# A change to a kernel

A Trainium2 kernel in raw Bass. Each change is traced through the code before it is run; then its result is given, and at the end why.

## The inputs

From the reference program:

~~~python
kernel_name = 'mk_conv_attn_hybrid_d2_conv_nchw512_r4_289ad9'
~~~

The reference program's inputs, by name, type and shape:

~~~text
x: float32 [16, 128, 16, 16]
L0_conv_Wq: float32 [16, 128]
L0_conv_bq: float32 [16]
L0_conv_Wk: float32 [16, 128]
L0_conv_bk: float32 [16]
L0_conv_Wv: float32 [128, 128]
L0_conv_bv: float32 [128]
L0_conv_gamma: float32 [1]
L1_attn_Wq: float32 [128, 128]
L1_attn_Wk: float32 [128, 128]
L1_attn_Wv: float32 [128, 128]
L1_attn_Wo: float32 [128, 128]
L1_ffn_router_w: float32 [128, 8]
L1_ffn_router_b: float32 [8]
L1_ffn_w1: float32 [8, 128, 256]
L1_ffn_b1: float32 [8, 256]
L1_ffn_wg: float32 [8, 256, 256]
L1_ffn_bg: float32 [8, 256]
L1_ffn_wv: float32 [8, 256, 256]
L1_ffn_bv: float32 [8, 256]
L1_ffn_w2: float32 [8, 256, 128]
L1_ffn_b2: float32 [8, 128]
~~~

## The kernel

This version passes the check below. Parts that the changes do not touch are left out, as marked.

~~~python
from contextlib import ExitStack
import concourse.bass as bass
import numpy as np
from concourse import mybir
F32 = mybir.dt.float32
F32R = mybir.dt.float32r
BF16 = mybir.dt.bfloat16
U32 = mybir.dt.uint32
I32 = mybir.dt.int32
ALU = mybir.AluOpType
ACT = mybir.ActivationFunctionType
AX = mybir.AxisListType
B = 16
C = 128
N = 256
P = 128
TPB = N // P
NT = B * TPB
TOK = B * N
KD = 16
H = 8
HD = 16
E = 8
TOP = 2
FF = 256
# ... lines 26 to 30 left out
QROWS = STACK + 3
# ... lines 32 to 39 left out
LANES = 12
# ... lines 41 to 43 left out
RAMP = 4
LAST_GROUP = RAMP + 1
# ... lines 46 to 49 left out
LATER_COLS = (("lower", P), ("awq", C), ("awk", C), ("awv", C), ("awo", 2 * C), ("rw", E), ("rb", E),
# ... lines 51 to 54 left out
def need(eng, sem, items, per=1, cap=None):
    v = items * per
    if isinstance(v, int):
        if cap is not None:
            v = min(v, cap * per)
        if v <= 0:
            return
    eng.wait_ge(sem, v)
def done(eng, sem, images, per=1, extra=0):
    v = images * per + extra
    if isinstance(v, int):
        v = min(v, B * per)
        if v <= 0:
            return
    eng.wait_ge(sem, v)
# ... lines 70 to 91 left out
def live(b):
    return not isinstance(b, int) or 0 <= b < B
def within(j):
    return not isinstance(j, int) or 0 <= j < ST
def pick(t, i, n=1):
    return t[:, bass.ds(i, n), :].rearrange("p a n -> p (a n)")
def front(b):
    return RAMP <= b < B
def steps(eng, step, last, first=RAMP - 1):
# ... lines 101 to 122 left out
def hybrid_block(nc, x, cols, w1_t, b1, wg, bg, wv, bv2, w2, b2, pad, out):
    ctx = ExitStack()
    with ctx:
# ... lines 126 to 133 left out
        A = sb("A", [P, E, 2 * FF])
# ... lines 135 to 167 left out
        vaug = [sb(f"vaug{p}", [P, TPB, H, 32]) for p in range(2)]
        mneg = [sb(f"mneg{p}", [P, H, TPB]) for p in range(2)]
        mrest = [sb(f"mrest{p}", [P, H * TPB]) for p in range(2)]
        mparts = [sb(f"mparts{p}", [P, 3, H * TPB], BF16) for p in range(2)]
        mrow = [sb(f"mrow{p}", [3 * H * TPB, P], BF16) for p in range(2)]
# ... lines 173 to 175 left out
        ao = [sb(f"ao{p}", [P, 2, N]) for p in range(2)]
# ... lines 177 to 218 left out
        qst = sb("qst", [P, RING, H * N], BF16)
        kst = sb("kst", [P, RING, H * N], BF16)
        vring = sb("vring", [P, RING, TPB * C])
        prob = sb("prob", [P, H, TPB, N])
        MX = [ps(f"MX{i}", [P, 2, N]) for i in range(2)]
        EX = [ps(f"EX{i}", [P, 2, N]) for i in range(2)]
        PV = ps("PV", [P, 2, N])
        W = [ps(f"W{i}", [P, 512]) for i in range(3)]
# ... lines 227 to 237 left out
        awo = col["awo"].rearrange("p (g c) -> p g c", g=2)
# ... lines 239 to 261 left out
        fold_w = [wgv[:], Ae_both[:], gT_both[:].rearrange("p q k n -> p q (k n)"),
                  xt_more[:].rearrange("p l k c -> p (l k c)")[:, 0:4 * FF].rearrange("p (k n) -> p k n", k=FF // P)]
        fold_w += [X[:, 4 * i:4 * i + 4, :].rearrange("p (k h) n -> p k (h n)", k=FF // P) for i in range(E - 4)]
        fold_1 = [w1s[:]] + [v[:] for v in ys] + [v[:] for v in yb] + [xT[0][:].rearrange("p (k c) -> p k c", c=C)]
# ... lines 266 to 272 left out
        banks = [t[:].rearrange("p a n -> p (a n)") for t in (*MX, *EX)] + [
            PV[:].rearrange("p a n -> p (a n)"), W[0][:], W[1][:], W[2][:]]
        gate_b = [t[:] for t in EX]
        val_b = [PV[:], W[0][:].rearrange("p (a n) -> p a n", a=2)]
        y_b = [W[1 + p][:, 0:2 * C].rearrange("p (k c) -> p k c", c=C) for p in range(2)]
        fin = [t[:].rearrange("p r n -> p (r n)").bitcast(F32)[:, 0:B // 2 * N].rearrange("p (b n) -> p b n", n=N)
               for t in (qst, kst)]
        names = """one_ld x_ld0 x_ld1 x_ld2 x_ld3 warm_ok f_ld c_ld z_pool z_dve g_bn g_ag g_sq g_m2 g_mm g_all g_sqm g_var
            g_eps g_rstd g_shift idb_ok xn_ok xs_ok kv_mm kv_ok q_mm q_ok vk_mm vk_ok out_mm x1_ok
            t1_mm T_ok bn1 agg1 nm1_ok ve1_ok rs1_ok nb1_ok tn1_ok t2_mm xnT_ok qk_mm hi_ok rest_ok
            mid_ok lo_ok v_mm v_ok vaug_ok parts_st stack_ld mx_mm mx_ok mp0 mr0 mp1 mp2 mT_mm mT_ok
            mrow_ld ex_mm ex_ok pv_mm oT_ok rden_ok onrm_ok ao_ok wo_mm t2_ok bn2 agg2 nm2_ok ve2_ok
            rs2_ok nb2_ok tn2_ok t3_mm x2T_ok rt_mm lg_ok z_cum ones_ok w_ld fold_ld0 fold_ld1 fold_ld2 fold_ld3 fold_ld4 fold_ld5 fold_ld6 fold_ld7 bgv_ld bgvT_mm bgvT_ok
            fold_mm A_ok fbias_mm brow_ok browT_mm bias_ok route lexp_ok rank_mm copy_ok tag_ok gate_ok
# ... lines 287 to 301 left out
        def _(sp):
# ... lines 303 to 305 left out
            def load_expert(e):
# ... lines 307 to 309 left out
                sp.dma_start(fold_1[e], w1_t[e].rearrange("(k f) d -> f k d", f=P)).then_inc(s[f"fold_ld{e}"], 16)
                for n, w in enumerate((wg, wv)):
                    sp.dma_start(fold_w[e][:, :, n * FF:(n + 1) * FF], w[e].rearrange("(k f) n -> f k n", f=P)
# ... lines 313 to 315 left out
            sp.dma_start(kst[STACK:QROWS, :, :].rearrange("p r n -> p (r n)").bitcast(F32),
                         pad[PADS].rearrange("p c -> (p c)")[0:(QROWS - STACK) * RING * H * N // 2].rearrange(
# ... lines 318 to 320 left out
            def step(t, p):
                b, q = t - 4, p
                if live(b):
                    ring = b % RING if isinstance(b, int) else sp.snap(b % RING)
                    done(sp, s["mT_ok"], b + 1)
                    for part in range(3):
                        d = qst[STACK + part:STACK + part + 1, bass.ds(ring, 1), :]
                        sp.dma_start(d.rearrange("p o (r t) -> p (o r) t", t=P),
                                     mrow[q][part * H * TPB:(part + 1) * H * TPB, :]
                                     ).then_inc(s["mrow_ld"], 16)
                b = t - 2
                if live(b):
                    ring = b % RING if isinstance(b, int) else sp.snap(b % RING)
                    done_after(sp, (s["x_ld0"], 16), (s["parts_st"], b + 1, 16),
                               (s["ex_mm"], b - RING + 1, H))
                    src = scr[bass.ds(b, 1)].rearrange("o a (d h) t -> (o a d) h t", h=H)
                    for dst, runs in ((qst, ((0, 3), (0, 2), (0, 1))), (kst, ((3, 6), (4, 6), (5, 6)))):
                        row = 0
                        for lo, hi in runs:
                            n = (hi - lo) * HD
                            sp.dma_start(dst[row:row + n, bass.ds(ring, 1), :].rearrange("p o (h t) -> p (o h) t", h=H),
# ... lines 342 to 353 left out
                if t == RAMP + 1:
# ... lines 355 to 358 left out
                if t == RAMP + 4:
                    sp.dma_start(b2s[:], b2.partition_broadcast(P)).then_inc(s["b2_ld"], 16)
                if t == RAMP + 6:
# ... lines 362 to 364 left out
                if t == RAMP:
# ... lines 366 to 375 left out
            sp.wait_ge(s["ao_ok"], B)
# ... lines 377 to 401 left out
        def _(pool):
# ... lines 403 to 431 left out
            def step(t, p):
                o = 1 - p
                b, q = t - 5, o
                if live(b):
                    done(pool, s["rden_ok"], b + 1)
                    done(pool, s["ao_ok"], b - 1)
# ... lines 438 to 447 left out
                if live(b):
                    m = mneg[q][:].rearrange("p h k -> p (h k)")
                    done_after(pool, met, (s["mx_ok"], b + 1, H), (s["mT_mm"], b - 1))
# ... lines 451 to 490 left out
        def _(act):
# ... lines 492 to 494 left out
            def head_exp(b, h):
                done(act, s["ex_mm"], b, H, h + 1)
                done(act, s["pv_mm"], b - 1, 2, h // 4 + 1)
                act.activation(prob[:, h, :, :], EX[h % 2][:], ACT.Exp, scale=SCALE).then_inc(s["ex_ok"], 1)
            def norm_x(b, p):
# ... lines 500 to 503 left out
                act.activation(xn[p][:], pick(X, b), ACT.Identity, scale=grstd[:, bass.ds(b, 1)],
                               bias=gshift[:, bass.ds(b, 1)]).then_inc(s["xn_ok"], 1)
            def norm_plus_x(b, p):
                done(act, s["x1_ok"], b - 1)
                act.activation(xs[p][:], pick(X, b), ACT.Identity, scale=grstd1[:, bass.ds(b, 1)],
                               bias=gshift[:, bass.ds(b, 1)]).then_inc(s["xs_ok"], 1)
            def layer_norm(b, q, rs, nb, tn, nb_ok, tn_ok, used):
                done_after(act, (s["c_ld"], 16), (s[nb_ok], b + 1), (s[used], b - 1))
                for k in range(TPB):
                    act.activation(tn[:, k, :], pick(T, TPB * b + k), ACT.Identity, scale=rs[q][:, k:k + 1],
# ... lines 514 to 516 left out
            def normed_columns(b, q):
                done(act, s["t2_mm"], b + 1)
                done(act, s["v_mm"], b - 1)
                act.copy(xnT[q][:], W[0][:, 0:N]).then_inc(s["xnT_ok"], 1)
            def vk_columns(b, q):
                done(act, s["vk_mm"], b + 1)
                done(act, s["out_mm"], b - 1)
                act.activation(vkz[q][0:KD, :], W[1][0:KD, 0:C], ACT.Copy,
                               scale=gamma_c).then_inc(s["vk_ok"], 1)
            def query(b, q, bank):
                done(act, s["q_mm"], b + 1)
                act.activation(qz[q][0:KD, :], bank, ACT.Identity, bias=bq_c).then_inc(s["q_ok"], 1)
            def rows_of_t(b):
                done(act, s["t1_mm"], b + 1)
                act.copy(pick(T, TPB * b, TPB), W[2][:, 0:N]).then_inc(s["T_ok"], 1)
            def hi_parts(b, q):
                done(act, s["qk_mm"], b + 1)
                done(act, s["parts_st"], b - 1, 16)
                act.copy(part(parts[q], 0), halves(W[0])).then_inc(s["hi_ok"], 1)
            def mid_parts(b, q):
                done(act, s["rest_ok"], b + 1)
                act.copy(part(parts[q], 1), halves(rest[q])).then_inc(s["mid_ok"], 1)
            def values(b, bank):
                done(act, s["v_mm"], b + 1)
                done(act, s["vaug_ok"], b - RING + 1)
                act.copy(pick(vring, b % RING), bank).then_inc(s["v_ok"], 1)
# ... lines 543 to 561 stand in the diff
                    vk_columns(t, p)
                b, q = t - 6, p
                if live(b):
                    done(act, s["t3_mm"], b + 1)
                    done(act, s["rt_mm"], b - 1)
                    act.copy(x2T[q][:], W[2][:, 0:N]).then_inc(s["x2T_ok"], 1)
                if live(t - 1):
                    hi_parts(t - 1, o)
                if front(t):
                    query(t, p, W[2][0:KD, 0:N])
                if t < RAMP:
                    norm_x(t + 1, o)
                    norm_plus_x(t + 1, o)
                b, q = t - 6, p
                if live(b):
                    done(act, s["tn2_ok"], b + 1, TPB)
                    act.copy(rows[q][:, 1, :, 0:C], rows[q][:, 0, :, 0:C]).then_inc(s["copy_ok"], 1)
                    act.copy(rows[q][:, :, :, C + 1].bitcast(U32), tgt[:, :, bass.ds(TPB * b, TPB)]).then_inc(s["tag_ok"], 1)
                if live(t - 1):
                    mid_parts(t - 1, o)
                b, q = t - 4, p
                if live(b):
                    done(act, s["v_ok"], b + 1)
                    done(act, s["pv_mm"], b - 1, 2)
# ... lines 586 to 602 stand in the diff
                    rows_of_t(t)
                if e:
                    head_exp(t - 4, 3)
                    head_exp(t - 4, 4)
                if e:
                    head_exp(t - 4, 5)
                if t >= RAMP and live(t + 1):
                    norm_x(t + 1, o)
                if e:
                    head_exp(t - 4, 6)
                if e:
                    head_exp(t - 4, 7)
                if t >= RAMP and live(t + 1):
                    norm_plus_x(t + 1, o)
                b, q = t - 3, o
                if live(b):
                    done(act, s["mT_mm"], b + 1)
# ... lines 620 to 628 stand in the diff
            norm_plus_x(0, 0)
            spare_q, spare_v = EX[0][0:KD, 0, :], PV[:, 0, :]
            query(0, 0, spare_q)
            vk_columns(0, 0)
            rows_of_t(0)
            norm_x(1, 1)
            first_norm(0, 0)
            normed_columns(0, 0)
            query(1, 1, spare_q)
            vk_columns(1, 1)
            norm_plus_x(1, 1)
            hi_parts(0, 0)
            norm_x(2, 0)
            rows_of_t(1)
            mid_parts(0, 0)
            values(0, spare_v)
            norm_plus_x(2, 0)
            query(2, 0, spare_q)
            vk_columns(2, 0)
            norm_x(3, 1)
            rows_of_t(2)
            norm_plus_x(3, 1)
            first_norm(1, 1)
            query(3, 1, spare_q)
            normed_columns(1, 1)
            vk_columns(3, 1)
            hi_parts(1, 1)
            rows_of_t(3)
            mid_parts(1, 1)
# ... lines 658 to 663 stand in the diff
            act.wait_ge(s["fold_mm"], E)
            act.wait_ge(s["fbias_mm"], E)
            act.wait_ge(s["bias_ok"], 2)
            for j in range(-2, ST + 1):
                i, q = j + 2, j % 2
                if within(i):
                    need(act, s["xT_mm"], i + 1)
                    need(act, s["val_mm"], i - 1)
                    act.copy(xT[q][:], MX[q][:, 0, :]).then_inc(s["xT_ok"], 1)
                i, q = j, j % 2
                if within(i):
                    e = expert_of(act, words, i)
                    need(act, s["gT_ok"], i - 1, 2)
                    act.wait_ge(s["gate_mm"], i + 1)
                    for k in range(2):
                        act.activation(sg[q][:, k, :], gate_b[q][:, k, :], ACT.Silu,
                                       bias=bias[:, bass.ds(e, 1), k:k + 1].rearrange("p o n -> p (o n)")
                                       ).then_inc(s["sg_ok"], 1)
                i, q = j - 1, (j - 1) % 2
                if within(i):
                    if i >= 4:
                        act.wait_ge(s[f"res_st{i % 4}"], 32 * (i // 4))
                    act.wait_ge(s["yb_ok"], i + 1)
                    for k in range(2):
                        act.activation(ys[i % 4][:, k, :], yb[q][:, k, :], ACT.Copy,
                                       scale=xt[i % LANES][:, k, C:C + 1]).then_inc(s["ys_ok"], 1)
            for n, bank in enumerate(banks):
                act.wait_ge(s["fin_mm"], n + 1)
                act.copy(pick(fin[n // 4], 2 * (n % 4), 2), bank).then_inc(s["fin_ok"], 1)
        @block.vector
        def _(dve):
# ... lines 695 to 713 left out
            def group_variance(lo, hi, again, means=None):
                v = slice(lo, hi)
                if means is None:
                    means = MX[0][:, 0, 2 * lo:2 * hi]
# ... lines 718 to 792 left out
            def send_to_slots(b, q):
                done(dve, s["rank_mm"], b + 1)
                dve.tensor_tensor(slot[q][:], W[2][:, 0:TPB * E].rearrange("p (k e) -> p k e", k=TPB),
# ... lines 796 to 806 left out
            def row_max(b, p, c):
                k, pair = c // 4, c % 4
                done(dve, s["mx_mm"], b, H, c + 1)
                if c == 0:
                    done(dve, s["mp2"], b - 1)
                dve.tensor_reduce(mneg[p][:, 2 * pair:2 * pair + 2, k], MX[c % 2][:], AX.X, ALU.max,
                                  negate=True).then_inc(s["mx_ok"], 1)
            def stats(b, q, st, ag, ve, nm, ready, bn, agg, ve_ok, nm_ok, used, route):
                done_after(dve, met, (s[ready], b + 1))
                for k in range(TPB):
                    dve.bn_stats(st[q][:, k, :], pick(T, TPB * b + k)).then_inc(s[bn], 1)
# ... lines 818 to 825 left out
            def key_values(b, q):
                done(dve, s["kv_mm"], b + 1)
                done(dve, s["vk_mm"], b - 1)
                dve.tensor_tensor(kvT[q][:], W[1][:, 0:TPB * (C + KD)].rearrange("p (k n) -> p k n", k=TPB),
                                  bkv_b.rearrange("p (o n) -> p o n", o=1).broadcast_to([P, TPB, C + KD]),
                                  ALU.add).then_inc(s["kv_ok"], 1)
            def first_sum(b, q):
# ... lines 833 to 835 left out
                dve.tensor_tensor(x1[q][:], W[1][:, 0:N], xs[q][:], ALU.add).then_inc(s["x1_ok"], 1)
            def first_stats(b, q, route):
                stats(b, q, st1, ag1, ve1, nm1, "T_ok", "bn1", "agg1", "ve1_ok", "nm1_ok", "nb1_ok", route)
            def remainder(b, q):
                done(dve, s["hi_ok"], b + 1)
                done(dve, s["lo_ok"], b - 1)
                dve.tensor_tensor(halves(rest[q]), halves(W[0]), part(parts[q], 0),
                                  ALU.subtract).then_inc(s["rest_ok"], 1)
            def bias_rows(i):
                dve.wait_ge(s["lo_ok"], B)
                dve.wait_ge(s["fbias_mm"], 4 * i + 4)
                dve.tensor_copy(brow[i], EX[i][:].rearrange("p a n -> p (a n)")).then_inc(s["brow_ok"], 1)
            def bias_columns(i):
                dve.wait_ge(s["browT_mm"], i + 1)
                v = EX[i][:].rearrange("p a n -> p (a n)").rearrange("p (e m r) -> p e m r", e=E // 2, r=32)
                dve.tensor_tensor(bias[:, 4 * i:4 * i + 4, :].rearrange("p e (n k) -> p e n k", n=2),
                                  v[:, :, :, 0].rearrange("p e (n k) -> p e n k", n=2),
                                  bgv[:, 4 * i:4 * i + 4], ALU.add).then_inc(s["bias_ok"], 1)
            def step(t, p):
                o = 1 - p
                m = live(t - 3)
                def row_maxima(*cs):
                    if m:
                        for c in cs:
                            row_max(t - 3, o, c)
                row_maxima(0)
                if front(t):
# ... lines 863 to 868 stand in the diff
                    done(dve, s["onrm_ok"], b - 1)
                    dve.transpose(oT[q][:].rearrange("p a r -> p (a r)"),
                                  PV[:].rearrange("p a n -> p (a n)")).then_inc(s["oT_ok"], 1)
                    done(dve, s["oT_ok"], b + 1)
                    dve.reciprocal(rden[q][:], oT[q][:, :, HD]).then_inc(s["rden_ok"], 1)
                if t == B + 3:
                    dve.wait_ge(s["bgvT_mm"], 1)
                    dve.tensor_copy(bgvT[:], MX[1][:, 0, 0:4 * E]).then_inc(s["bgvT_ok"], 1)
                    dve.wait_ge(s["bgvT_ok"], 1)
                row_maxima(1, 2)
                b, q = t - 5, o
                if live(b):
                    done(dve, s["onrm_ok"], b + 1)
                    done(dve, s["wo_mm"], b - 1)
                    dve.transpose(ao[q][:].rearrange("p a n -> p (a n)"),
                                  onrm[q][:].rearrange("p a r -> p (a r)")).then_inc(s["ao_ok"], 1)
                if live(t - 1):
                    remainder(t - 1, o)
                if t == LAST_GROUP:
                    group_variance(*GN[3], 3, W[1][:, 0:2 * (B - GN[3][0])])
                b, q = t - 6, p
                if live(b):
                    done(dve, s["rt_mm"], b + 1)
                    dve.tensor_tensor(lg[q][:], W[1][:, 0:TPB * E].rearrange("p (k e) -> p k e", k=TPB),
                                      along(rb_b, TPB), ALU.add).then_inc(s["lg_ok"], 1)
                    done(dve, s["lg_ok"], b + 1)
                    route = router(b, q)
                else:
                    route = iter(())
                def maximum(c):
                    next(route, None)
# ... lines 900 to 910 stand in the diff
                if t == LAST_GROUP + 1:
                    group_scales(*GN[3], 3)
                maximum(5)
                next(route, None)
                b, q = t - 5, o
                if live(b):
                    done(dve, s["wo_mm"], b + 1)
                    dve.tensor_tensor(pick(T, TPB * b, TPB), pick(T, TPB * b, TPB), W[0][:, 0:N],
                                      ALU.add).then_inc(s["t2_ok"], 1)
                maximum(6)
                next(route, None)
                maximum(7)
                if front(t):
                    first_stats(t, p, route)
                b, q = t - 5, o
                if live(b):
                    stats(b, q, st2, ag2, ve2, nm2, "t2_ok", "bn2", "agg2", "ve2_ok", "nm2_ok", "nb2_ok", route)
                if t in (LAST_GROUP - 2, LAST_GROUP - 1):
                    lo, hi = GN[3]
                    channel_stats(*((lo, (lo + hi) // 2), ((lo + hi) // 2, hi))[t - LAST_GROUP + 2])
                if t == LAST_GROUP - 1:
                    channel_moments(*GN[3], 3)
# ... lines 933 to 939 stand in the diff
            first_sum(0, 0)
            group_variance(*GN[1], 1)
            first_stats(0, 0, iter(()))
            group_scales(*GN[1], 1)
            key_values(1, 1)
            channel_stats(*GN[2])
            first_sum(1, 1)
            remainder(0, 0)
            key_values(2, 0)
            first_stats(1, 1, iter(()))
            first_sum(2, 0)
            channel_moments(*GN[2], 2)
            key_values(3, 1)
            group_variance(*GN[2], 2)
            first_stats(2, 0, iter(()))
            group_scales(*GN[2], 2)
            first_sum(3, 1)
            remainder(1, 1)
            first_stats(3, 1, iter(()))
            dve.wait_ge(s["c_ld"], 16)
            dve.tensor_copy(tri[:], col["lower"]).then_inc(s["idb_ok"], 1)
            steps(dve, step, B + 7)
            n_tab = [0]
            def tab(ins):
                n_tab[0] += 1
                ins.then_inc(s["tab"], 1)
                dve.wait_ge(s["tab"], n_tab[0])
            dve.tensor_tensor(cend[:], cum[1][:, 1], mask[1][:, 1], ALU.add).then_inc(s["cend_ok"], 1)
            dve.wait_ge(s["cnt_mm"], 1)
            dve.wait_ge(s["pv_mm"], 2 * B)
            tab(dve.tensor_copy(cnt[:], W[0][:, 0:E]))
            dve.tensor_copy(cnt_i[:], cnt[:]).then_inc(s["cnt_ok"], 1)
            tab(dve.tensor_tensor(cmp_, cnt[:].rearrange("p (e o) -> p e o", o=1).broadcast_to([P, E, MAXT]),
                                  along(slot_step, E), ALU.is_gt))
            tab(dve.tensor_reduce(tiles_e[:], cmp_, AX.X, ALU.add))
            tab(dve.tensor_tensor(upto[:], along(tiles_e[:], E), upto_c.rearrange("p (a b) -> p a b", a=E),
                                  ALU.mult))
            tab(dve.tensor_reduce(ends[:], upto[:], AX.X, ALU.add))
            tab(dve.tensor_tensor(past, tile_no.rearrange("p (j o) -> p j o", o=1).broadcast_to([P, ST, E]),
                                  along(ends[:], ST), ALU.is_ge))
            tab(dve.tensor_reduce(te[:], past, AX.X, ALU.add))
            tab(dve.tensor_tensor(pastn, past, along(tiles_e[:], ST), ALU.mult))
            tab(dve.tensor_reduce(tstart[:], pastn, AX.X, ALU.add))
            tab(dve.tensor_tensor(toff[:], tile_no, tstart[:], ALU.subtract))
            tab(dve.tensor_scalar(toff2[:], toff[:], float(PAIR), None, ALU.mult))
            dve.scalar_tensor_tensor(table_b[:], te[:], float(SLOTS), toff2[:], ALU.mult,
                                     ALU.add).then_inc(s["tab_ok"], 1)
            tab(dve.memset(te1[:], 0.0))
            tab(dve.tensor_scalar(te1[:, 0:ST], te[:], float(E - 1), None, ALU.min))
# ... lines 989 to 994 stand in the diff
            dve.wait_ge(s["fold_mm"], E)
            dve.wait_ge(s["fbias_mm"], E)
            dve.wait_ge(s["A_ok"], E)
            for j in range(-2, ST + 1):
                i, q = j + 2, j % 2
                if within(i):
                    need(dve, s["val_mm"], i - 1)
                    dve.tensor_copy(Ae[q], pick(A, expert_of(dve, words, i))).then_inc(s["Ae_ok"], 1)
                i, q = j, j % 2
                if within(i):
                    e = expert_of(dve, words, i)
                    need(dve, s["y_mm"], i - 1)
                    dve.wait_ge(s["val_mm"], i + 1)
                    for k in range(2):
                        dve.wait_ge(s["sg_ok"], 2 * i + k + 1)
                        dve.scalar_tensor_tensor(gT[q][:, k, :], val_b[q][:, k, :],
                                                 bias[:, bass.ds(e, 1), 2 + k:3 + k].rearrange("p o n -> p (o n)"),
                                                 sg[q][:, k, :], ALU.add, ALU.mult).then_inc(s["gT_ok"], 1)
                i, q = j - 1, (j - 1) % 2
                if within(i):
                    e = expert_of(dve, words, i)
                    need(dve, s["ys_ok"], i - 1, 2)
                    dve.wait_ge(s["y_mm"], i + 1)
                    dve.tensor_tensor(yb[q][:], y_b[q], b2s[:, bass.ds(e, 1), :].broadcast_to([P, 2, C]),
# ... lines 1019 to 1025 left out
        def _(pe):
            def group_means(lo, hi, again, means=None):
                pe.wait_ge(s["g_m2"], again + 1)
                if means is None:
                    means = MX[0][:, 0, 2 * lo:2 * hi]
# ... lines 1031 to 1038 left out
            def max_scores(b, c):
# ... lines 1040 to 1042 left out
                done(pe, s["mx_ok"], b, H, c - 1)
                if b == 0 and c == 0:
                    pe.wait_ge(s["g_all"], 3)
                for u in range(2):
                    h = 2 * pair + u
                    mm = pe.matmul(MX[c % 2][:, u, :], stack(qst, b, h, k * P, P), stack(kst, b, h),
                                   start=True, stop=True)
                mm.then_inc(s["mx_mm"], 1)
            def exp_scores(b, h):
                if h == 0:
                    done(pe, s["mrow_ld"], b + 1, 48)
                done(pe, s["ex_ok"], b, H, h - 1)
                for k in range(TPB):
                    mm = pe.matmul(EX[h % 2][:, k, :], stack(kst, b, h, k * P, P, QROWS),
                                   stack(qst, b, h, rows=QROWS), start=True, stop=True)
                mm.then_inc(s["ex_mm"], 1)
            def weigh(b, q, g):
# ... lines 1060 to 1062 left out
                done(pe, s["ex_ok"], b, H, 4 * g + 4)
                for k in range(TPB):
                    for j in range(4):
                        mm = pe.matmul(PV[32 * j:32 * j + 32, g, :], vaug[q][:, k, 4 * g + j, :],
                                       prob[:, 4 * g + j, k, :], start=(k == 0), stop=(k == TPB - 1))
                mm.then_inc(s["pv_mm"], 1)
            def key_values(b, q):
                done(pe, s["xn_ok"], b + 1)
                done(pe, s["x1_ok"], b)
                for k in range(TPB):
                    mm = pe.matmul(W[1][:, k * (C + KD):(k + 1) * (C + KD)], xn[q][:, k * P:(k + 1) * P],
                                   wkv, start=True, stop=True)
                mm.then_inc(s["kv_mm"], 1)
            def query(b, q, bank):
                if b < RAMP:
                    done(pe, s["q_ok"], b)
                pe.matmul(bank, wq, xn[q][:], start=True, stop=True).then_inc(s["q_mm"], 1)
            def value_by_key(b, q):
                done(pe, s["kv_ok"], b + 1)
                for k in range(TPB):
                    mm = pe.matmul(W[1][0:KD, 0:C], kvT[q][:, k, C:C + KD], kvT[q][:, k, 0:C],
                                   start=(k == 0), stop=(k == TPB - 1))
                mm.then_inc(s["vk_mm"], 1)
            def conv_output(b, q):
                done(pe, s["vk_ok"], b + 1)
                done(pe, s["q_ok"], b + 1)
                pe.matmul(W[1][:, 0:N], vkz[q][:], qz[q][:], start=True, stop=True).then_inc(s["out_mm"], 1)
            def rows_of_t(b, q):
                done(pe, s["x1_ok"], b + 1)
                if b < RAMP:
                    done(pe, s["T_ok"], b)
                for k in range(TPB):
                    mm = pe.transpose(W[2][:, k * P:(k + 1) * P], x1[q][:, k * P:(k + 1) * P], ident)
                mm.then_inc(s["t1_mm"], 1)
            def normed_columns(b, q):
                done(pe, s["tn1_ok"], b + 1, TPB)
                for k in range(TPB):
                    mm = pe.transpose(W[0][:, k * P:(k + 1) * P], tn1[q][:, k, :], ident)
                mm.then_inc(s["t2_mm"], 1)
            def query_keys(b, q):
                done(pe, s["xnT_ok"], b + 1)
                pe.matmul(W[0][:, 0:N], awq, xnT[q][:], start=True, stop=True)
                pe.matmul(W[0][:, N:2 * N], awk, xnT[q][:], start=True, stop=True).then_inc(s["qk_mm"], 1)
            def values(b, q, bank):
                if b < RAMP:
                    done(pe, s["v_ok"], b)
                for k in range(TPB):
# ... lines 1110 to 1123 stand in the diff
            def fold_whole(*experts):
                for e in experts:
                    for k in range(FF // P):
                        fold(e, k)
            def fold_bias(*experts):
                for e in experts:
                    pe.wait_ge(s[f"fold_ld{e}"], 48)
                    pe.wait_ge(s["ex_ok"], B * H)
                    i, at = e // 4, e % 4 * P
                    for k in range(FF // P):
                        for n in range(4):
                            mm = pe.matmul(EX[i][32 * n:32 * n + 32].rearrange("p a n -> p (a n)")[:, at:at + P],
                                           b1c[:, e, k:k + 1].broadcast_to([P, 32]),
                                           fold_w[e][:, k, n * P:(n + 1) * P],
                                           start=(k == 0), stop=(k == FF // P - 1))
                    mm.then_inc(s["fbias_mm"], 1)
            def bias_to_columns(i):
                pe.wait_ge(s["brow_ok"], i + 1)
                for n in range(4):
                    mm = pe.transpose(EX[i][:].rearrange("p a n -> p (a n)")[:, n * P:(n + 1) * P],
                                      brow[i][:, n * P:(n + 1) * P], ident)
                mm.then_inc(s["browT_mm"], 1)
            def step(t, p):
                o = 1 - p
                def maxima(*cs):
                    if live(t - 3):
                        for c in cs:
                            max_scores(t - 3, c)
                def exps(*hs):
                    if live(t - 4):
                        for h in hs:
                            exp_scores(t - 4, h)
                maxima(0)
                if front(t):
                    key_values(t, p)
                if t == RAMP:
                    pe.wait_ge(s["z_pool"], 5)
# ... lines 1161 to 1166 stand in the diff
                    pe.transpose(W[2][0:3 * H * TPB, 0:P // 2].bitcast(BF16),
                                 mparts[q][:].rearrange("p a r -> p (a r)"), idb[:]).then_inc(s["mT_mm"], 1)
                b, q = t - 7, o
                if live(b):
                    done(pe, s["route"], b, ROUTE, ROUTE - 4)
                    done(pe, s["T_ok"], t)
                    done(pe, s["mT_ok"], t - 3)
                    pe.matmul(W[2][:, 0:TPB * E], tri[:], mask[q][:].rearrange("p k e -> p (k e)"),
                              start=True, stop=False)
                    pe.matmul(W[2][:, 0:TPB * E], ones[:], cum[q][:].rearrange("p k e -> p (k e)"),
# ... lines 1177 to 1184 stand in the diff
                maxima(1)
                if front(t):
                    value_by_key(t, p)
                maxima(2)
                b, q = t - 6, p
                if live(b):
                    done(pe, s["tn2_ok"], b + 1, TPB)
                    done(pe, s["T_ok"], t)
                    done(pe, s["mT_ok"], t - 3)
                    done(pe, s["route"], t - 7, ROUTE, ROUTE - 3)
# ... lines 1195 to 1205 stand in the diff
                    done(pe, s["x2T_ok"], t - 5)
                    done(pe, s["T_ok"], t)
                    done(pe, s["mT_ok"], t - 3)
                    query(t, p, W[2][0:KD, 0:N])
                if t == LAST_GROUP:
                    done(pe, s["vk_ok"], t + 1)
                    group_means(*GN[3], 3, W[1][:, 0:2 * (B - GN[3][0])])
                b, q = t - 6, p
                if live(b):
                    done(pe, s["x2T_ok"], b + 1)
                    done(pe, s["vk_ok"], t + 1)
                    done(pe, s["x1_ok"], t)
                    for k in range(TPB):
# ... lines 1219 to 1231 stand in the diff
                    done(pe, s["x2T_ok"], t - 5)
                    if t == RAMP - 1:
                        pe.wait_ge(s["T_ok"], RAMP)
                    values(t - 1, o, W[2][:, 0:N])
                maxima(4)
                exps(0)
                if front(t):
                    done(pe, s["lg_ok"], t - 5)
                    if t == LAST_GROUP:
                        pe.wait_ge(s["g_all"], 4)
# ... lines 1242 to 1261 stand in the diff
                    done(pe, s["v_ok"], t)
# ... lines 1263 to 1268 stand in the diff
                exps(6, 7)
            spare_q, spare_v = EX[0][0:KD, 0, :], PV[:, 0, :]
            key_values(0, 0)
            query(0, 0, spare_q)
            value_by_key(0, 0)
            conv_output(0, 0)
            group_means(*GN[1], 1)
            rows_of_t(0, 0)
            key_values(1, 1)
            query(1, 1, spare_q)
            pe.wait_ge(s["c_ld"], 16)
            normed_columns(0, 0)
            value_by_key(1, 1)
            query_keys(0, 0)
            conv_output(1, 1)
            values(0, 0, spare_v)
            rows_of_t(1, 1)
            key_values(2, 0)
            query(2, 0, spare_q)
            value_by_key(2, 0)
            conv_output(2, 0)
            rows_of_t(2, 0)
            key_values(3, 1)
            query(3, 1, spare_q)
            group_means(*GN[2], 2)
            value_by_key(3, 1)
            normed_columns(1, 1)
            conv_output(3, 1)
# ... lines 1297 to 1306 stand in the diff
            pe.wait_ge(s["bias_ok"], 2)
            words = expert_words(pe, packed)
            for j in range(-2, ST + 1):
                i, q = j + 2, j % 2
                if within(i):
                    pe.wait_ge(s[f"slot_ld{i % LANES}"], 16 * (i // LANES + 1))
                    need(pe, s["xT_ok"], i - 1)
                    for k in range(2):
                        mm = pe.transpose(MX[q][:, 0, k * P:(k + 1) * P], xt[i % LANES][:, k, 0:C], ident)
                    mm.then_inc(s["xT_mm"], 1)
                i, q = j, j % 2
                if within(i):
                    need(pe, s["sg_ok"], i - 1, 2)
                    pe.wait_ge(s["Ae_ok"], i + 1)
                    pe.wait_ge(s["xT_ok"], i + 1)
                    for n in range(4):
                        if n == 2:
                            need(pe, s["gT_ok"], i - 1, 2)
                        o = (gate_b, val_b)[n // 2][q][:, n % 2, :]
                        f = slice(n * P, (n + 1) * P)
                        mm = pe.matmul(o, Ae[q][:, f], xT[q][:], start=True, stop=True)
                        if n % 2 == 1:
                            mm.then_inc(s[("gate_mm", "val_mm")[n // 2]], 1)
                i, q = j - 1, (j - 1) % 2
                if within(i):
                    e = expert_of(pe, words, i)
                    need(pe, s["yb_ok"], i - 1)
                    pe.wait_ge(s["gT_ok"], 2 * i + 2)
                    for u in range(2):
                        for k in range(FF // P):
                            mm = pe.matmul(y_b[q][:, u, :], gT[q][:, k, u * P:(u + 1) * P],
                                           w2s[:, bass.ds(e, 1), k, :].rearrange("p o c -> p (o c)"),
                                           start=(k == 0), stop=(k == FF // P - 1))
                    mm.then_inc(s["y_mm"], 1)
            free = ((s["xT_ok"], ST), (s["sg_ok"], 2 * ST), (s["gT_ok"], 2 * ST), (s["yb_ok"], ST))
            for n, bank in enumerate(banks):
# ... lines 1343 to 1346 left out
                for k in range(4):
                    pe.matmul(bank[:, k * P:(k + 1) * P], T[:, 4 * n + k, :], ident, start=(k == 0), stop=False)
            for n, bank in enumerate(banks):
                pe.wait_ge(s["sum"], n + 1)
                for k in range(4):
                    mm = pe.matmul(bank[:, k * P:(k + 1) * P], y0[:, 4 * n + k, :], ident, start=False, stop=(k == 3))
                mm.then_inc(s["fin_mm"], 1)
def kernel(**inputs):
# ... lines 1355 to 1358 left out
    def by_head(w):
        return w.T.reshape(C, H, HD).transpose(0, 2, 1).reshape(C, C)
# ... lines 1361 to 1364 left out
    small = {
# ... lines 1366 to 1368 left out
        "awo": wo.reshape(P, 2 * C), "rw": a["L1_ffn_router_w"], "rb": a["L1_ffn_router_b"], **tables,
# ... lines 1370 to 1386 left out
~~~

## The check

Each version is built for the chip and then run in the instruction-level simulator with its race detector on. The run must end, and the outputs must be finite and agree with the reference within bounds. A version can fail by a data race, a semaphore race, a deadlock, NaN or inf, wrong values, a read of memory that it has not written, or a refusal by the build. The simulator fills memory that was never written with NaN and refuses most reads of bytes that still belong to an earlier tile.

## Change 1, to the kernel above

~~~diff
--- before.py
+++ after.py
@@ -543,19 +543,21 @@
             def folded(*experts):
                 for e in experts:
                     act.wait_ge(s["fold_mm"], e + 1)
-                    act.copy(pick(A, e), MX[e % 2][:].rearrange("p a n -> p (a n)")).then_inc(s["A_ok"], 1)
+                    act.copy(pick(A, e), (EX[1] if e < 2 else MX[e % 2])[:].rearrange("p a n -> p (a n)")).then_inc(s["A_ok"], 1)
             def step(t, p):
                 o = 1 - p
                 e = live(t - 4)
+                if t == RAMP:
+                    folded(1)
                 if live(t - 1):
                     first_norm(t - 1, o)
+                if t == RAMP - 1:
+                    folded(0)
                 b, q = t - 6, p
                 if live(b):
                     rows_sent(act, b - 2, q)
                     done(act, s["gate_ok"], b - 1)
                     layer_norm(b, q, rs2, nb2, rows2[q], "nb2_ok", "tn2_ok", "t3_mm")
-                if t == B + 4:
-                    folded(2, 3)
                 if live(t - 1):
                     normed_columns(t - 1, o)
                 if front(t):
@@ -586,17 +588,18 @@
                     act.copy(vaug[q][:, :, :, 0:HD].rearrange("p k h d -> p (k h) d"),
                              pick(vring, b % RING).rearrange("p (r d) -> p r d", d=HD)
                              ).then_inc(s["vaug_ok"], 1)
-                if t == B + 3:
-                    folded(0, 1)
                 if live(t - 1):
                     values(t - 1, W[2][:, 0:N])
+                if t == B + 3:
+                    for h in range(3):
+                        head_exp(t - 4, h)
                 b, q = t - 6, p
                 if live(b):
                     done(act, s["route"], b, ROUTE, 1)
                     for k in range(TPB):
                         act.activation(lexp[q][:, k, :], lg[q][:, k, :], ACT.Exp,
                                        bias=lneg[q][:, k, :]).then_inc(s["lexp_ok"], 1)
-                if e:
+                if e and t != B + 3:
                     for h in range(3):
                         head_exp(t - 4, h)
                 if front(t):
@@ -620,9 +623,9 @@
                     done(act, s["mrow_ld"], b - 1, 48)
                     act.copy(mrow[q][:], W[2][0:3 * H * TPB, 0:P // 2].bitcast(BF16)).then_inc(s["mT_ok"], 1)
                 if t == B + 4:
-                    folded(4, 5)
+                    folded(2)
                 if t == B + 5:
-                    folded(6, 7)
+                    folded(3, 4)
             act.wait_ge(s["f_ld"], 16)
             act.dma_start(cs[:, N_FIRST:], cols[:, N_FIRST:]).then_inc(s["c_ld"], 16)
             norm_x(0, 0)
@@ -658,6 +661,7 @@
             values(1, spare_v)
             steps(act, step, B + 6)
             pad_slots(act, range(E // 2, E), "pad2_st")
+            folded(5, 6, 7)
             act.wait_ge(s["tab_ok"], 2)
             words = expert_words(act, packed)
             act.wait_ge(s["lo_ok"], B)
@@ -863,6 +867,8 @@
                     key_values(t, p)
                 if live(t - 7):
                     send_to_slots(t - 7, o)
+                if t == B + 5:
+                    bias_rows(1)
                 b, q = t - 5, o
                 if live(b):
                     done(dve, s["pv_mm"], b + 1, 2)
@@ -900,11 +906,6 @@
                     row_maxima(c)
                     next(route, None)
                 next(route, None)
-                if t == B + 4:
-                    bias_rows(0)
-                if t == B + 5:
-                    bias_columns(0)
-                    bias_columns(1)
                 row_maxima(3, 4)
                 if front(t):
                     first_sum(t, p)
@@ -933,7 +934,7 @@
                 for _ in route:
                     pass
                 if t == B + 4:
-                    bias_rows(1)
+                    bias_rows(0)
             key_values(0, 0)
             channel_stats(*GN[1])
             channel_moments(*GN[1], 1)
@@ -989,6 +990,8 @@
             tab(dve.tensor_tensor(te8[:], te1[:].rearrange("p (g u) -> p g u", u=8), along(powers, WORDS), ALU.mult))
             with nc.allow_low_precision(reason="whole numbers below 2 ** 24, summed in float32"):
                 dve.tensor_reduce(packed[:], te8[:], AX.X, ALU.add).then_inc(s["tab_ok"], 1)
+            bias_columns(0)
+            bias_columns(1)
             dve.wait_ge(s["tab_ok"], 2)
             words = expert_words(dve, packed)
             dve.wait_ge(s["b2_ld"], 16)
@@ -1110,14 +1113,28 @@
                     mm = pe.matmul(bank[:, k * C:(k + 1) * C], xnT[q][:, k * P:(k + 1) * P], awv,
                                    start=True, stop=True)
                 mm.then_inc(s["v_mm"], 1)
+            def projection(b, q):
+                done(pe, s["ao_ok"], b + 1)
+                done(pe, s["rest_ok"], b + 5)
+                done(pe, s["t2_ok"], b)
+                for k in range(TPB):
+                    for g in range(2):
+                        mm = pe.matmul(W[0][:, k * C:(k + 1) * C], ao[q][:, g, k * P:(k + 1) * P],
+                                       awo[:, g, :], start=(g == 0), stop=(g == 1))
+                mm.then_inc(s["wo_mm"], 1)
             def fold(e, k):
+                early = e < 2
                 if k == 0:
                     pe.wait_ge(s[f"fold_ld{e}"], 48)
-                    pe.wait_ge(s["mx_ok"], B * H)
-                    need(pe, s["A_ok"], e - 1)
-                    if e == 1:
+                    if early:
+                        need(pe, s["A_ok"], e)
+                    else:
+                        pe.wait_ge(s["mx_ok"], B * H)
+                        pe.wait_ge(s["A_ok"], max(2, e - 1))
+                    if e == 3:
                         pe.wait_ge(s["bgvT_ok"], 1)
-                mm = pe.matmul(MX[e % 2][:].rearrange("p a n -> p (a n)"), fold_1[e][:, k, :], fold_w[e][:, k, :],
+                bank = EX[1] if early else MX[e % 2]
+                mm = pe.matmul(bank[:].rearrange("p a n -> p (a n)"), fold_1[e][:, k, :], fold_w[e][:, k, :],
                                start=(k == 0), stop=(k == FF // P - 1))
                 if k == FF // P - 1:
                     mm.then_inc(s["fold_mm"], 1)
@@ -1161,6 +1178,7 @@
                     pe.wait_ge(s["one_ld"], 16)
                     pe.wait_ge(s["ones_ok"], 1)
                     pe.wait_ge(s["idb_ok"], 2)
+                    pe.wait_ge(s["A_ok"], 2)
                 b, q = t - 4, p
                 if live(b):
                     done_after(pe, (s["c_ld"], 16), (s["mp2"], b + 1), (s["T_ok"], t), (s["v_ok"], t - 1))
@@ -1177,8 +1195,6 @@
                               start=False, stop=True).then_inc(s["rank_mm"], 1)
                 if live(t - 5):
                     weigh(t - 5, o, 1)
-                if t == B + 4:
-                    fold_whole(2, 3)
                 if live(t - 1):
                     done(pe, s["t2_ok"], t - 5)
                     normed_columns(t - 1, o)
@@ -1195,11 +1211,12 @@
                     for k in range(TPB):
                         mm = pe.transpose(W[2][:, k * P:(k + 1) * P], rows2[q][:, k, :], ident)
                     mm.then_inc(s["t3_mm"], 1)
+                if t == B + 4:
+                    fold(2, 0)
                 if t == B + 3:
                     pe.wait_ge(s["bgv_ld"], 48)
                     pe.wait_ge(s["mx_ok"], B * H)
                     pe.transpose(MX[1][:, 0, 0:4 * E], bgvr[:], ident[0:4 * E, 0:4 * E]).then_inc(s["bgvT_mm"], 1)
-                    fold_whole(0)
                 if live(t - 1):
                     query_keys(t - 1, o)
                 if front(t):
@@ -1219,13 +1236,14 @@
                         mm = pe.matmul(W[1][:, k * E:(k + 1) * E], x2T[q][:, k * P:(k + 1) * P], rw,
                                        start=True, stop=True)
                     mm.then_inc(s["rt_mm"], 1)
-                if t == B + 3:
-                    fold_whole(1)
                 if t == B + 4:
-                    fold_bias(0, 1, 2, 3)
+                    fold(2, 1)
+                    projection(t - 5, o)
+                    fold_bias(*range(E))
                 if t == B + 5:
+                    bias_to_columns(0)
                     bias_to_columns(1)
-                    fold_whole(6, 7)
+                    fold_whole(3, 4)
                 maxima(3)
                 if live(t - 1):
                     done(pe, s["q_ok"], t + 1)
@@ -1242,20 +1260,8 @@
                     conv_output(t, p)
                 exps(1)
                 maxima(5)
-                b, q = t - 5, o
-                if live(b):
-                    done(pe, s["ao_ok"], b + 1)
-                    done(pe, s["rest_ok"], t)
-                    done(pe, s["t2_ok"], b)
-                    for k in range(TPB):
-                        for g in range(2):
-                            mm = pe.matmul(W[0][:, k * C:(k + 1) * C], ao[q][:, g, k * P:(k + 1) * P],
-                                           awo[:, g, :], start=(g == 0), stop=(g == 1))
-                    mm.then_inc(s["wo_mm"], 1)
-                if t == B + 4:
-                    fold_bias(4, 5, 6, 7)
-                    fold_whole(4, 5)
-                    bias_to_columns(0)
+                if live(t - 5) and t != B + 4:
+                    projection(t - 5, o)
                 exps(2)
                 maxima(6)
                 if front(t):
@@ -1263,6 +1269,8 @@
                     rows_of_t(t, p)
                 exps(3)
                 maxima(7)
+                if t == RAMP - 1:
+                    fold_whole(1)
                 exps(4, 5)
                 if live(t - 4):
                     weigh(t - 4, p, 0)
@@ -1297,10 +1305,12 @@
             query_keys(1, 1)
             rows_of_t(3, 1)
             values(1, 1, spare_v)
+            fold_whole(0)
             steps(pe, step, B + 7)
             pe.wait_ge(s["cend_ok"], 1)
             pe.wait_ge(s["t2_ok"], B)
             pe.matmul(W[0][:, 0:E], ones[:], cend[:], start=True, stop=True).then_inc(s["cnt_mm"], 1)
+            fold_whole(5, 6, 7)
             pe.wait_ge(s["tab_ok"], 2)
             pe.wait_ge(s["w_ld"], 16)
             pe.wait_ge(s["A_ok"], E)
~~~

### Trace

1. The diff, in order.
- Act `folded`: experts 0 and 1 are read from EX[1], the others from MX[e % 2].
- Act `step`: `folded(1)` at t=4 and `folded(0)` at t=3; `folded(0,1)` and `folded(2,3)` removed.
- Act t=19: `head_exp(15, 0..2)` moves ahead of the lexp activations.
- Act t=20 folds 2, t=21 folds 3 and 4, the tail folds 5, 6, 7.
- DVE: `bias_rows(0)` at the end of t=20, `bias_rows(1)` early in t=21, `bias_columns` after the tables.
- PE: `projection` becomes a function (W[0]); `fold` has new banks and A_ok thresholds; `A_ok >= 2` is awaited at t=4; folds and bias folds move.

2. Early bank. PE runs `fold_whole(0)` before the steps. EX[1] is [P, 2, 256] fp32, one 2 KiB bank. The printed prologue uses EX[0] as `spare_q`, plus PV, MX[0] and W, not EX[1]. Fold 0 calls `need(A_ok, 0)`, which returns; k=0 has start and k=1 has stop. Act waits `fold_mm >= 1` and copies to A[0]. Fold 1 at PE t=3 waits `A_ok >= 1`. Act at t=4 waits `fold_mm >= 2`. The first `exp_scores` write of EX[1] is at t=4, after `pe.wait_ge(s["A_ok"], 2)`. Each bank handover is ordered both ways.

3. Could these early folds cycle? Act at t=3 needs only fold 0, which PE issues before its steps. PE reaches fold 1 after `maxima(7)` for image 0, which needs DVE maxima and the stacks, and Act step 3 for `t-1`. None needs Act step 4. No cycle among the printed waits.

4. Are `fold_ld0` and `fold_ld1` reached early? Each expert has three DMAs, 48 in all, matching the wait. `load_expert` is printed but its call sites are not. If SP issued expert 0 only in a step at t=4 or later, SP would first wait on `mT_ok`, which PE gives at t=4, and PE would be held in the prologue. The deciding lines are left out, so this stays an exposure rather than a finding.

5. Later banks. Thresholds `max(2, e-1)` give e=2:2, 3:2, 4:3, 5:4, 6:5, 7:6. Fold 4 overwrites MX[0] after expert 2 is copied; fold 5 overwrites MX[1] after expert 3; folds 6 and 7 follow suit. MX[0] before fold 2 is covered by `mx_ok >= 128`. MX[1] held the bgv transpose, and fold 3 waits `bgvT_ok`. Fold 2 splits into k=0 and k=1 with matmuls between them, but none of those lies in MX[0], so the written-bits stay; the Trainium skill (PSUM) limits the clear to the bank and quadrants written.

6. Act t=19 reorder. Lexp for image 13 now follows `head_exp(15, 2)`. That needs PE `exps(2)`, after `projection(14)`, which waits `ao_ok 15`, `rest_ok`, `t2_ok 14`. DVE does ao(14) before the router at t=19, and t2(13) was at t=18. PE's rank block needs route(12), and rt(13) needs x2T(13), which Act copies earlier in the step. DVE's router may wait on lexp, but nothing before PE `exps(2)` needs the router for 13. `pv_mm >= 29` for head 0 comes from `weigh(14, 0)` at t=18. The ring does not close.

7. `projection`: `rest_ok` of b+5 equals the old t. At t=20, b=15: `done` caps it at 16; `t2_ok 15` orders the prior W[0] read. `ao_ok 16` needs `weigh(15, 1)`, issued earlier in PE t=20. DVE's router at t=20 needs rt(14), also earlier on PE. It is skipped at the old place by `t != B + 4`. For a loop value, existing `t == ...` tests must already be false, so the negation is true.

8. Bias folds. All eight run at t=20 after `ex_ok >= 128`, reached in Act t=19. They fill EX[0] for e=0..3 and EX[1] for e=4..7, in order, so `fbias_mm` 4 and 8 name complete banks. DVE then copies row 0 and row 1; `brow_ok` 1 and 2 now come in order 0, 1. PE waits 1 then 2 before overwriting EX[0], EX[1]. `bias_rows(1)` sits behind `send_to_slots(14)`, whose rank matmul precedes the column transposes on PE t=21. DVE's lg(15) needs rt(15), which PE also issues before them. No cycle.

9. `bias_columns` waits `browT_mm` 1 and 2, and PE's gate matmuls into EX wait `bias_ok 2`. Could table scratch overwrite `brow` before PE reads it? DVE tables start after `cnt_mm`, and the Trainium skill (TensorE) says matmuls complete in program order, so those transposes are over. What `cmp_` and `past` alias is left out; folds 5 to 7 now overlap the tables, reading X, yb and xT[0].

10. Tail. PE folds 5 and 6 need A_ok 4 and 5, both given by Act at t=21; fold 7 needs 6, given by `folded(5, 6, 7)` after `pad_slots`. Act's copy of 5 waits `fold_mm >= 6`, from PE. DVE reaches `tab_ok 2` without any of folds 5 to 7. Its `bias_columns` needs only t=21 work.

11. Reuse of fold operands: DVE waits `fold_mm >= E` before Ae, gT and yb; Act waits the same before xT and ys. Slot loads into `xt_more` need table results in any sensible order; fold 3 at PE t=21 precedes `cnt_mm`, so it is finished. A is read only after `A_ok >= E`.

12. Weighing. The printed lines close every bank handover and each wait has an earlier supplier. The riskiest new access is fold 0 and 1 in EX[1], closed by `pe.wait_ge(s["A_ok"], 2)` at t=4. What remains open is the unprinted timing of the expert loads (a hang) and unprinted aliases of table scratch (a race). The forecast is a pass with that reserve.

Verdict before the run: it passes the check (chance of passing: 69 in 100).

### Result

The version deadlocked.

~~~text
DeadlockException: Deadlock detected!
simulate(): machine quiescent with 9 timeline(s) still parked — deadlock:
  Core 0: ACT waits for PE, PE waits for ACT.
  Core 0: ACT is stuck at I-2272 (TensorCopy, kernel.py:624): mT_mm (Sem159) is 0 and must be >= 1. PE I-8259 (Matmult, kernel.py:1185) would add 1, but comes 2 instructions after I-8257, where PE is stuck; 15 more instructions would add to it.
  Core 0: PE is stuck at I-8257 (EventSemaphore, just before kernel.py:1185): A_ok (Sem197) is 1 and must be >= 2. ACT I-2274 (TensorCopy, kernel.py:546) would add 1, but comes 1 instruction after I-2272, where ACT is stuck; 6 more instructions would add to it.
  Core 0: SP is stuck at I-98 (DMACopy, kernel.py:328): mT_ok (Sem160) is 0 and must be >= 1. ACT I-2272 (TensorCopy, kernel.py:624) would add 1, but ACT is stuck at it; 15 more instructions would add to it.
  Core 0: DVE is stuck at I-4690 (TensorReduce, kernel.py:816): mx_mm (Sem153) is 9 and must be >= 10. PE I-8265 (Matmult, kernel.py:1051) would add 1, but comes 6 instructions after I-8257, where PE is stuck; 118 more instructions would add to it.
  Core 0: PL is stuck at I-1098 (EventSemaphore, just before kernel.py:428): mid_ok (Sem146) is 3 and must be >= 4. ACT I-2292 (TensorCopy, kernel.py:538) would add 1, but comes 12 instructions after I-2272, where ACT is stuck; 12 more instructions wo
~~~

## Trying a fix

Act I-2272 is the `mrow` copy that ends its step t=3, for image t-3 = 0; it needs `mT_mm` >= 1. PE gives that count in its step t=4 (b = t-4 = 0), at I-8259. PE is parked two instructions earlier, at I-8257, the added `pe.wait_ge(s["A_ok"], 2)`. The second `A_ok` comes from `folded(1)`, Act I-2274, at the start of Act step t=4, behind I-2272. Step 3 missed this ring. SP, DVE and PL hang behind it; PL's line is cut. A repair that moves PE's wait must let the transpose go first yet still hold image 0's first write of EX[1], which is head 1 in `exp_scores`. The wait belongs there; heads before it use EX[0]. The later printed `A_ok` waits have suppliers that need nothing behind them.

~~~diff
--- before.py
+++ after.py
@@ -1055,4 +1055,6 @@
                 if h == 0:
                     done(pe, s["mrow_ld"], b + 1, 48)
+                if b == 0 and h == 1:
+                    pe.wait_ge(s["A_ok"], 2)
                 done(pe, s["ex_ok"], b, H, h - 1)
                 for k in range(TPB):
@@ -1179,5 +1181,4 @@
                     pe.wait_ge(s["ones_ok"], 1)
                     pe.wait_ge(s["idb_ok"], 2)
-                    pe.wait_ge(s["A_ok"], 2)
                 b, q = t - 4, p
                 if live(b):
~~~

PE now issues image 0's `mT_mm`, Act copies `mrow` and reaches `folded(1)`, whose `fold_mm` 2 was issued at PE t=3. The wait still stands before EX[1] is overwritten, so no race opens there. The test on b and h has the form used in `max_scores`. The remaining risk is a second fault hidden so far: left-out aliases of the table scratch beside folds 5 to 7, or load timing near t=20. A pass is likelier than not. Chance of passing: 74 in 100.

The patched version passed the check.

The run confirms that moving the `A_ok` wait to head 1 ends the deadlock and that the check finds no second fault behind it; the patched version was not run on a chip. It cures the fault: the first `exp_scores` write of EX[1] still waits for `folded(1)`, no order is added, and no part of the change is given up. Running `folded(1)` in Act step 3, directly ahead of the `mT_mm` wait, would also break this ring.

## Why change 1 failed

The rule comes from the code and the message: each stream stops at its first unmet wait, so a wait may not stand ahead of anything that its supplier needs first. Before the change, Act's first fold copy came at t=19 and PE had no `A_ok` wait at t=4, so nothing held the transpose for image 0 behind a fold copy.

A chip would hang too, since both semaphore waits are unsatisfiable; that was not run.

The trace in hindsight. Step 3 went wrong at "No cycle among the printed waits." Its sentence before, "None needs Act step 4", holds for how PE reaches fold 1, but the step never asked what Act must pass before `folded(1)`. The printed tail of Act's step, `b, q = t - 3, o` with `done(act, s["mT_mm"], b + 1)`, is live at t=3, and the printed PE hunk puts the new wait directly ahead of the block ending in `.then_inc(s["mT_mm"], 1)`. Those two places show the cycle.

Step 2 was right that the `A_ok >= 2` wait protects EX[1], but did not ask what else the wait holds back.

Step 4 says that PE gives `mT_ok`; PE gives `mT_mm`, and Act's copy gives `mT_ok`. Its worry about late loads of experts 0 and 1 did not occur: `A_ok` 1 and `mx_mm` 9 show that PE passed both load waits.

Step 12 named the PE wait as the closing line of the riskiest access, though where it stood it was half of the deadlock. Its claim that "each wait has an earlier supplier" is false for that wait. Of its two reserves, loads and aliases of table scratch, neither failed the patched version.

To carry over. When software-pipelined streams gain a cross-engine wait, list what the supplying engine must pass before its increment, including the tail of its previous step, and check that none of it is produced behind the new wait, directly or through another engine.
